# A change to a kernel

A Trainium2 kernel in raw Bass. Each change is traced through the code before it is run; then its result is given, and at the end why.

## The inputs

From the reference program:

~~~python
kernel_name = 'mk_xattn_ffn_d2_seqx_r8_e70cd4'
~~~

The reference program's inputs, by name, type and shape:

~~~text
x: float32 [8, 128, 128]
ctx_1024: float32 [8, 128, 128]
mask_BxSxS2_ik1: int32 [8, 128, 128]
mask_1x1xSxS2_ik1: int32 [1, 1, 128, 128]
L0_xattn_Wq: float32 [128, 128]
L0_xattn_Wk: float32 [128, 128]
L0_xattn_Wv: float32 [128, 128]
L0_xattn_Wo: float32 [128, 128]
L0_ffn_w_gate: float32 [512, 128]
L0_ffn_w_up: float32 [512, 128]
L0_ffn_w_down: float32 [128, 512]
L1_xattn_Wq: float32 [8, 8]
L1_xattn_Wk: float32 [8, 8]
L1_xattn_Wv: float32 [8, 8]
L1_xattn_Wo: float32 [128, 128]
L1_xattn_bo: float32 [128]
L1_ffn_W1: float32 [8, 256, 128]
L1_ffn_b1: float32 [8, 256]
L1_ffn_W2: float32 [8, 128, 256]
L1_ffn_b2: float32 [8, 128]
L1_ffn_Wg: float32 [8, 128]
L1_ffn_bg: float32 [8]
~~~

## The kernel

This version passes the check below. Parts that the changes do not touch are left out, as marked.

~~~python
from contextlib import ExitStack
import concourse.bass as bass
from concourse import mybir
F32 = mybir.dt.float32
BF16 = mybir.dt.bfloat16
I32 = mybir.dt.int32
ALU = mybir.AluOpType
ACT = mybir.ActivationFunctionType
AX = mybir.AxisListType
P = 128
NB = 8
H, DH = 16, 8
UNITS = 2 * NB
GROUPS = H // 2
PARTS = 6
HALF = 64
HROWS = PARTS * DH
ROWS = HALF + HROWS
MROWS = ROWS + 6
INNER = 512
E, HID = 8, 256
ZCH = E * HID // P
MASKED = -(2.0 ** 100)
KSLOTS = 5
EPS = 1e-5
ROUND = 12582912.0
QMAX = 127.0
ATTN_SCALE = (DH ** -0.5, P ** -0.5)
C_ID, C_IOTA, C_FROM1, C_FROM2 = 0, P, P + E, P + 1 + E
C_N = P + 2 + E
BANK = {"max": "A", "gate": "A", "up": "A", "y": "A", "exp": "B", "z": "B", "xT": "P", "q": "P", "fxT": "P",
        "mxT": "P", "kv": "X", "hT": "X", "down": "X", "logit": "X", "wm": "X", "qb": "Q", "qs": "Q",
        "pv": "O", "oT": "O", "aT": "O", "wo": "O"}
RING = {"A": 2, "B": 2, "P": 1, "X": 1, "Q": 1, "O": 1}
READERS = {"max": ("dve.max",), "gate": ("dve.z1",), "up": ("dve.up",), "y": ("dve.y",), "exp": ("act.exp",),
           "z": ("act.z",), "xT": ("act.xT",), "q": ("dve.rq",), "fxT": ("act.fxT",), "mxT": ("act.mxT",),
           "kv": ("dve.rk",), "hT": ("act.hT",), "down": ("dve.dn",), "logit": ("dve.lg",), "wm": ("dve.wm",),
           "qb": ("act.qb",), "qs": ("act.qs",), "pv": ("act.pv",), "oT": ("dve.at",), "aT": ("act.aT",),
           "wo": ("dve.wo",)}
UNIT_ORDER = ((0, 0), (0, 1), (0, 2), (0, 3), (0, 4), (0, 5), (0, 6), (1, 0), (0, 7), (1, 1), (1, 2),
              (1, 3), (1, 4), (1, 5), (1, 6), (1, 7))
ATTENTION = (
    ("dve.st", 1),
    ("dve.ag", 1, "dve.st"),
    ("pool.pw", 1, "dve.ag"),
    ("dve.nm", 1, "pool.pw"),
    ("pe.kv", 1),
    ("act.kh", 1, "pe.kv"),
    ("act.v", 1, "pe.kv"),
# ... lines 50 to 86 left out
STEPS = (
# ... lines 88 to 135 left out
ONCE = (
# ... lines 137 to 145 left out
ONCE_FOR = {(0, "pe.gate"): ("dve.wc",), (0, "pe.up"): ("dve.wc",), (0, "pe.down"): ("dve.wc",),
            (0, "dve.qc"): ("dve.wm",), (1, "pe.max"): ("pool.m1",), (1, "pe.y"): ("dve.bp",)}
TIME = {
# ... lines 149 to 173 left out
SLOTS = {"dve.nm": ((2, "pe.xT"),), "act.kh": ((2, "sp.ks"),), "act.v": ((KSLOTS, "pe.pv"),),
# ... lines 175 to 179 left out
LAYER_SLOTS = (
    {"dve.fn": ((2, "dve.xr"),), "dve.xr": ((2, "dve.xq"),), "dve.xq": ((2, "pe.fxT"),),
     "act.fxT": ((2, "pe.gate"), (2, "pe.up")), "act.th": ((1, "dve.z1"),), "dve.z1": ((1, "dve.up"),),
     "dve.up": ((2, "dve.hr"),), "dve.hr": ((1, "dve.hq"),), "dve.hq": ((2, "pe.hT"),), "act.hT": ((2, "pe.down"),)},
    {"dve.fn": ((2, "pe.mxT"),), "act.mxT": ((2, "pe.z"), (2, "pe.logit")), "act.z": ((2, "pe.y"),),
     "dve.y": ((2, "pool.sum"),), "pool.sum": ((2, "sp.out"),)},
)
ARRIVES = {"dve.st": (4.2, 7.2), "pe.kv": (5.0, 7.2), "dve.mk": (10.5, 10.5), "dve.ws": (12.0, 12.5, 13.0),
           "pool.m1": (13.5,), "pool.xb": (15.0,), "dve.bp": (16.0,), "pe.logit": (21.0,), "pe.xT": (5.0,)}
AFTER_LAYER0 = ("dve.st", "pool.xb")
LATENCY = 0.1
SAME = 0.03
PATIENCE = 0.01
START = (-36, -22, 2, -46, 42, 62, 14, 36, 63, 53, 102, 61, 36, 4, 44, -80)
BIAS = (
    {"dve.ws": 21, "pe.wm": 27, "dve.wm": -76, "dve.wa": -25, "dve.wb": -2, "dve.wc": -27, "pool.m1": 72,
     "dve.bp": 103, "dve.mk": 206, "dve.st": -36, "dve.ag": 3, "pool.pw": 163, "dve.nm": -12, "pe.kv": 75,
     "act.kh": 74, "act.v": 103, "dve.rk": 22, "pool.km": -15, "pool.kl": 41, "sp.ks": -36, "pe.xT": 26,
     "act.xT": 88, "pe.q": -127, "act.qh": 105, "dve.rq": -49, "pool.qm": -169, "pool.ql": -174,
     "pe.qs": -10, "act.qs": -193, "pe.max": -27, "dve.max": -24, "dve.m1": -114, "dve.mr": 38,
     "dve.m2": -157, "dve.m3": -14, "pe.qb": -112, "act.qb": 208, "pe.exp": -128, "act.exp": 12,
     "pe.pv": 35, "act.pv": -60, "pe.oT": -227, "dve.rd": 7, "dve.at": -147, "pe.aT": -35, "act.aT": -83,
     "pe.wo": -104, "dve.wo": -135, "dve.fs": 25, "dve.fa": -120, "pool.fp": 20, "dve.fn": -50,
     "dve.q0": -270, "dve.qa": -67, "dve.qi": 207, "dve.qc": -69, "dve.xr": 35, "dve.xq": 309,
     "pe.fxT": -26, "act.fxT": -89, "pe.gate": 18, "act.th": -26, "dve.z1": 55, "pe.up": 38, "dve.up": 152,
     "dve.h0": 42, "dve.h1": -186, "dve.h2": -13, "dve.h3": 44, "dve.hr": -29, "dve.hq": -109,
     "pe.hT": -149, "act.hT": -42, "pe.down": 39, "dve.dn": 23},
    {"pool.xb": -21, "dve.st": 76, "dve.ag": -117, "pool.pw": -44, "dve.nm": -106, "pe.kv": 170,
     "act.kh": 230, "act.v": 195, "dve.rk": -61, "pool.km": 27, "pool.kl": 24, "sp.ks": -208, "pe.xT": -78,
     "act.xT": -61, "pe.q": -67, "act.qh": -166, "dve.rq": -109, "pool.qm": -27, "pool.ql": -166,
     "pe.qs": 170, "act.qs": 84, "pe.max": -179, "dve.max": -60, "dve.m1": -109, "dve.mr": -126,
     "dve.m2": -125, "dve.m3": -236, "pe.qb": -35, "act.qb": -16, "pe.exp": 105, "act.exp": -28,
     "pe.pv": -69, "act.pv": -101, "pe.oT": 25, "dve.rd": 178, "dve.at": 95, "pe.aT": -21, "act.aT": -247,
     "pe.wo": -134, "dve.wo": -4, "dve.fs": -47, "dve.fa": -50, "pool.fp": -208, "dve.fn": -77,
     "pe.mxT": 165, "act.mxT": 73, "pe.logit": 57, "dve.lg": 257, "dve.t8": 34, "dve.td": -6,
     "dve.ti": -252, "dve.tc": 56, "act.e": -24, "dve.c1": 28, "dve.c2": -62, "dve.c3": -66, "dve.c4": -81,
     "dve.c5": -50, "pe.z": 73, "act.z": -89, "pe.y": 208, "dve.y": -160, "pool.sum": 175, "sp.out": 22},
)
def steps_of(n):
    return (ONCE if n == 0 else ()) + STEPS[UNIT_ORDER[n][0]]
def plan():
    number = {unit: n for n, unit in enumerate(UNIT_ORDER)}
    parts = [{s[0]: s[1] for s in ONCE + steps} for steps in STEPS]
    queues = {}
# ... lines 224 to 233 left out
    def ready(name, n, i, before):
        l, b = UNIT_ORDER[n]
        needs = [(s, n, -(-(i + 1) * parts[l][s] // parts[l][name]) - 1) for s in before]
        for ring, reader in SLOTS.get(name, ()):
            if n >= ring:
                needs.append((reader, n - ring, parts[0][reader] - 1))
        for ring, reader in LAYER_SLOTS[l].get(name, ()):
            if b >= ring:
                needs.append((reader, number[l, b - ring], parts[l][reader] - 1))
        if name in AFTER_LAYER0 and l == 1:
            needs.append(("dve.dn", number[0, b], 0))
        if b == 0:
            needs += [(s, 0, parts[0][s] - 1) for s in ONCE_FOR.get((l, name), ())]
        if name == "dve.bp" and i:
            needs.append((name, n, i - 1))
        if name.startswith("pe."):
            bank = BANK[name[3:]]
# ... lines 251 to 274 left out
        first, t, name, engine = best
# ... lines 276 to 283 left out
def build(nc, x, ctxT, mask0, mask0T, mask1, mask1T, w0q, w0kv, w0o, w1q, w1kv, w1o, bo,
# ... lines 285 to 288 left out
    def place(name, n):
        return n if name in in_attention else units[n][1] if name not in {s[0] for s in ONCE} else 0
    fills, before = {}, {}
# ... lines 292 to 296 left out
    with ExitStack() as ctx:
        def sb(name, shape, dt=F32):
            return ctx.enter_context(nc.sbuf_tensor(name, shape, dt))
        def sem(name):
            return ctx.enter_context(nc.semaphore(name))
        banks = {k: [ctx.enter_context(nc.psum_tensor(f"ps_{k}{i}", [P, 512], F32)) for i in range(RING[k])]
                 for k in "ABPQOX"}
        done = {name: sem("done_" + name.replace(".", "_")) for name in counts if not name.startswith("sp.")}
        def psum(name, u, i=0):
            return banks[BANK[name]][before[name, u, i][0]]
        def after(eng, step, u, i=None):
            eng.wait_ge(done[step], u * counts[step] + (counts[step] if i is None else i + 1))
        def ends(ins, step):
            ins.then_inc(done[step], 1)
        def wait_free(eng, name, u, i=0):
            last = before[name, u, i][1]
            if last is not None:
                for reader in READERS[last[0]]:
                    after(eng, reader, last[1], last[2])
        def wait_landed(eng, n):
            eng.wait_ge(ks_landed[n % 2], 16 * (n // 2 + 1))
# ... lines 318 to 320 left out
        m0_i = sb("m0_i", [P, NB, P], I32)
        m0T_i = sb("m0T_i", [P, NB, P], I32)
        m1_i = sb("m1_i", [P, P], I32)
        m1T_i = sb("m1T_i", [P, P], I32)
# ... lines 325 to 328 left out
        wq_sb = [sb(f"wq{l}_sb", [P, P]) for l in range(2)]
        wkv_sb = [sb(f"wkv{l}_sb", [P, 2 * P]) for l in range(2)]
        wo_sb = [sb(f"wo{l}_sb", [P, P]) for l in range(2)]
        bo_sb = sb("bo_sb", [P, P])
        wf_sb = sb("wf_sb", [P, 3, INNER])
# ... lines 334 to 338 left out
        w1_sb = sb("w1_sb", [P, ZCH, P])
        w2_sb = sb("w2_sb", [P, ZCH, P])
        b1_sb = sb("b1_sb", [P, ZCH])
        b2_sb = sb("b2_sb", [P, E * P])
        b2_f = sb("b2_f", [P, E * P])
        b2_h = sb("b2_h", [P, E * P], BF16)
        b2_p = sb("b2_p", [P, E * P], BF16)
        gT_sb = sb("gT_sb", [P, E])
        gb_sb = sb("gb_sb", [P, E])
        cst_sb = sb("cst_sb", [P, C_N])
        id_b = sb("id_b", [P, P], BF16)
        rows3 = sb("rows3", [P, P], BF16)
        ones = sb("ones", [P, P])
        ident = cst_sb[:, C_ID:C_ID + P]
        iota = cst_sb[:, C_IOTA:C_IOTA + E]
        st6 = sb("st6", [P, 4, NB, 6])
        mv = sb("mv", [P, 4, NB, 2])
        hv = sb("hv", [P, 4, NB, 1])
        ry = sb("ry", [P, 4, NB, 1])
        half = sb("half", [P, 1])
        xh = sb("xh", [P, 2, P])
        fh = sb("fh", [P, 2, 2, P])
        xT = sb("xT", [P, 2, P])
        qst = sb("qst", [P, 3, GROUPS, P], BF16)
        kst = sb("kst", [P, 2, 2, GROUPS, P], BF16)
        qr = sb("qr", [P, 2, P])
        kr = sb("kr", [P, 2, P])
# ... lines 366 to 370 left out
        nm = sb("nm", [P, 2, H])
# ... lines 372 to 376 left out
        fs = sb("fs", [P, NB, 16])
        xr = sb("xr", [P, 2, P])
        xq = sb("xq", [P, 2, P], BF16)
        xqT = sb("xqT", [P, 2, P], BF16)
        th = sb("th", [P, INNER])
        z1 = sb("z1", [P, INNER])
        z2 = sb("z2", [P, 2, INNER])
        hr = sb("hr", [P, INNER])
        hq = sb("hq", [P, 2, INNER], BF16)
        hqT = sb("hqT", [P, 2, 4, P], BF16)
        mxT = sb("mxT", [P, 2, P])
        lg = sb("lg", [P, NB, 4, E])
        top_i = sb("top_i", [P, NB, E], mybir.dt.uint32)
        ls = sb("ls", [P, NB, 12])
        comb = sb("comb", [P, NB, E])
        hid = sb("hid", [P, 2, ZCH, P])
        yc = sb("yc", [P, 2, E, P])
        out_sb = sb("out_sb", [P, 2, P])
        s_cst, s_x0, s_x, s_ctx0, s_ctx, s_wq, s_wkv, s_w1, s_wo, s_b2, s_moe = [sem(n + "_in") for n in (
            "cst", "x0", "x", "ctx0", "ctx", "w0q", "w0kv", "w1", "w0o", "b2", "moe")]
        s_mask, s_mask1 = [sem("mask0_in"), sem("mask0T_in")], [sem("mask1_in"), sem("mask1T_in")]
        s_wf = [sem(f"wf_in{k}") for k in range(3)]
        zeros_ready, ones_ready, id_ready = sem("zeros_ready"), sem("ones_ready"), sem("id_ready")
        bank_zero, last_out_ready, last_sum = sem("bank_zero"), sem("last_out_ready"), sem("last_sum")
        ks_landed = [sem("ks_landed0"), sem("ks_landed1")]
        s_out = [sem("out_stored0"), sem("out_stored1")]
        var_ready, small_ready = sem("var_ready"), sem("small_ready")
        sum_ready = sem("sum_ready")
        def q_parts(n, first, parts):
            st = qst[:, n % 3, :, :].rearrange("p g (j c) -> p (g j) c", j=2)
            return st[:, :, first * DH:(first + parts) * DH].rearrange("p h (c r) -> p h c r", c=parts)
        def k_part(n, odd, part):
            base = kst[:, n % 2, :, :, :]
            row = [list(d) for d in base.ap][0]
            at = base.offset + (2 * part + odd) * DH
            return bass.AP(base.tensor, at, [row, [P, GROUPS], [GROUPS * P + HALF, 2], [1, DH]])
        def k_copies(n, odd, j, first=0, parts=3):
            st = kst[:, n % 2, j, :, HALF * j:HALF * j + HROWS].rearrange("p g (c t r) -> p g c t r", c=3, t=2)
            return st[:, :, first:first + parts, odd, :]
        def grp(ap):
            return ap.rearrange("p (h r) -> p h r", h=H)
        def copies(ap, parts):
            return grp(ap).unsqueeze(2).broadcast_to([P, H, parts, DH])
        def by_pair(ap):
            return ap.rearrange("p (g j r) -> p g j r", g=GROUPS, j=2)
        def key_copies(ap, j, parts):
            return by_pair(ap)[:, :, j, :].unsqueeze(2).broadcast_to([P, GROUPS, parts, DH])
        def head_max(n):
            st = qst[:, n % 3, :, ROWS:MROWS].rearrange("p g (j c) -> p g j c", j=2)
            return st, mx[:, n % 2, :].rearrange("p (g j) -> p g j", j=2), nm[:, n % 2, :].rearrange(
                "p (g j) -> p g j", j=2)
        block = ctx.enter_context(nc.Block())
        @block.sync
        def _(sp):
            sp.dma_start(x_sb[:, 0, :], x[0]).then_inc(s_x0, 16)
            sp.dma_start(cst_sb[:, :], cst).then_inc(s_cst, 16)
            sp.dma_start(x_sb[:, 1:NB, :], x[1:NB].rearrange("b t d -> t b d")).then_inc(s_x, 16)
            sp.dma_start(m0_i[:, :, :], mask0.rearrange("b q k -> q b k")).then_inc(s_mask[0], 16)
            sp.dma_start(m0T_i[:, :, :], mask0T).then_inc(s_mask[1], 16)
            sp.dma_start(wo_sb[0][:, :], w0o).then_inc(s_wo, 16)
            for k, src in enumerate((wg, wu, wd)):
                sp.dma_start(wf_sb[:, k, :], src).then_inc(s_wf[k], 16)
            sp.dma_start(m1_i[:, :], mask1).then_inc(s_mask1[0], 16)
            sp.dma_start(m1T_i[:, :], mask1T).then_inc(s_mask1[1], 16)
            for dst, src in ((wq_sb[1], w1q), (wkv_sb[1], w1kv), (wo_sb[1], w1o),
                             (bo_sb, bo.partition_broadcast(P))):
                sp.dma_start(dst[:, :], src).then_inc(s_w1, 16)
            sp.dma_start(b2_sb[0:3, :], mb2.partition_broadcast(3)).then_inc(s_b2, 16)
            sp.dma_start(w1_sb[:, :, :], m1T).then_inc(s_moe, 16)
            sp.dma_start(w2_sb[:, :, :], m2T).then_inc(s_moe, 16)
            sp.dma_start(b1_sb[:, :], mb1).then_inc(s_moe, 16)
            sp.dma_start(gT_sb[:, :], gT).then_inc(s_moe, 16)
            sp.dma_start(gb_sb[:, :], gb.partition_broadcast(P)).then_inc(s_moe, 16)
            for name, n, _ in order["sp"]:
                b = units[n][1]
                if name == "ks":
                    after(sp, "pool.kl", n)
                    if n >= KSLOTS:
                        after(sp, "pe.exp", n - KSLOTS)
                    if n >= 2:
                        wait_landed(sp, n - 2)
                    sp.dma_start_transpose(kblk[:, n % KSLOTS, :, :, :].rearrange("p j g k -> p (j g) k"),
                                           kst[:, n % 2, :, :, :].rearrange("p j g c -> p (j g c)")
                                           ).then_inc(ks_landed[n % 2], 16)
                if name == "out":
                    if b < NB - 1:
                        after(sp, "pool.sum", b)
                    else:
                        sp.wait_ge(last_out_ready, 1)
                    sp.dma_start(out[b], out_sb[:, b % 2, :]).then_inc(s_out[b % 2], 16)
            for stored in s_out:
                sp.wait_ge(stored, 8 * NB)
        @block.gpsimd
        def _(pool):
            zeros = lambda ap: pool.memset(ap.bitcast(F32), 0.0)
            small, sums = [0], [0]
            def power(k, b, step, u):
                pool.tensor_scalar(hv[:, k, b, 0:1], mv[:, k, b, 1:2], EPS, None, ALU.add).then_inc(var_ready, 1)
                small[0] += 1
                pool.wait_ge(var_ready, small[0])
                ends(pool.tensor_tensor(ry[:, k, b, :], hv[:, k, b, 0:1], half[:, :], ALU.pow), step)
            def sum_part(ins):
                ins.then_inc(sum_ready, 1)
                sums[0] += 1
                pool.wait_ge(sum_ready, sums[0])
            pool.memset(half[:, :], -0.5).then_inc(small_ready, 1)
            for i in range(2):
                zeros(kst[:, i, :, :, :]).then_inc(small_ready, 1)
            zeros(qst[:, 0, :, :])
            pool.wait_ge(small_ready, 3)
            for i in range(2):
                for j in range(2):
                    pool.memset(kst[:, i, j, :, ROWS + 3 * j:ROWS + 3 * j + 3], 1.0).then_inc(zeros_ready, 1)
            pool.memset(v_sb[:, :, :, DH:DH + 1], 1.0).then_inc(zeros_ready, 1)
            pool.memset(ones[:, :], 1.0).then_inc(ones_ready, 1)
            pool.memset(rows3[:, :], 0.0).then_inc(small_ready, 1)
            pool.memset(b2_p[:, :], 0.0)
            zeros(qst[:, 1:3, :, :]).then_inc(zeros_ready, 1)
            pool.wait_ge(small_ready, 4)
            pool.memset(rows3[0:3, :], 1.0).then_inc(ones_ready, 1)
            for name, n, i in order["pool"]:
                l, b = units[n]
                if name == "pw":
                    after(pool, "dve.ag", n)
                    power(2 * l, b, "pool.pw", n)
                if name == "fp":
                    after(pool, "dve.fa", n)
                    power(2 * l + 1, b, "pool.fp", n)
                if name == "km":
                    after(pool, "dve.rk", n)
                    for j in range(2):
                        ins = pool.tensor_copy(k_copies(n, 0, j, 1, 2), key_copies(kr[:, n % 2, :], j, 2))
                    ends(ins, "pool.km")
                if name == "kl":
                    after(pool, "pool.km", n)
                    ends(pool.tensor_tensor(k_part(n, 0, 0), by_pair(kr[:, n % 2, :]), k_part(n, 0, 1),
                                            ALU.subtract), "pool.kl")
                if name == "qm":
                    after(pool, "dve.rq", n)
                    ends(pool.tensor_copy(q_parts(n, 3, 2), copies(qr[:, n % 2, :], 2)), "pool.qm")
                if name == "ql":
                    after(pool, "pool.qm", n)
                    ends(pool.tensor_tensor(q_parts(n, 5, 1)[:, :, 0, :], grp(qr[:, n % 2, :]),
                                            q_parts(n, 3, 1)[:, :, 0, :], ALU.subtract), "pool.ql")
                if name == "m1":
                    for src in s_mask1:
                        pool.wait_ge(src, 16)
                    pool.tensor_scalar(m1_b[:, :], m1_i[:, :], 0.0, MASKED, ALU.is_equal, ALU.mult)
                    ends(pool.tensor_scalar(m1T_b[:, :], m1T_i[:, :], 0.0, MASKED, ALU.is_equal, ALU.mult), "pool.m1")
                if name == "xb":
                    if b == 0:
                        pool.wait_ge(s_w1, 64)
                    after(pool, "dve.dn", b)
                    ends(pool.tensor_tensor(xb_sb[:, b, :], x_sb[:, b, :], bo_sb[:, :], ALU.add), "pool.xb")
# ... lines 531 to 539 left out
        def _(pe):
            def maxima_scores(n, i):
                l, b = units[n]
                if i == 0:
                    after(pe, "act.qs", n)
                    wait_landed(pe, n)
                    if l == 0:
                        after(pe, "dve.mk", b)
                    elif b == 0:
                        after(pe, "pool.m1", 0)
                wait_free(pe, "max", n, i)
                o = psum("max", n, i)
                m = (m0_b[:, b, :] if l == 0 else m1_b[:, :]).unsqueeze(1).broadcast_to([P, 4, P])
                pe.matmul(o[:, :].rearrange("p (h k) -> p h k", h=4), id_b[:, :], m, start=True, stop=False)
                for g in (2 * i, 2 * i + 1):
                    mm = pe.matmul(o[:, 256 * (g % 2):256 * (g % 2) + 256].rearrange("p (j k) -> p j k", j=2),
                                   qT[0:ROWS, n % 2, g, :], kblk[0:ROWS, n % KSLOTS, :, g, :],
                                   start=False, stop=(g % 2 == 1))
                ends(mm, "pe.max")
            def shifted_scores(n, i):
                l, b = units[n]
                if i == 0:
                    after(pe, "act.qb", n)
                wait_free(pe, "exp", n, i)
                o = psum("exp", n, i)
                m = (m0T_b[:, b, :] if l == 0 else m1T_b[:, :]).unsqueeze(1).broadcast_to([P, 4, P])
                pe.matmul(o[:, :].rearrange("p (h k) -> p h k", h=4), id_b[:, :], m, start=True, stop=False)
                for h in range(4 * i, 4 * i + 4):
                    mm = pe.matmul(o[:, P * (h % 4):P * (h % 4 + 1)], kblk[0:MROWS, n % KSLOTS, h % 2, h // 2, :],
                                   qmT[0:MROWS, n % 2, h // 2, :], start=False, stop=(h % 4 == 3))
                ends(mm, "pe.exp")
            def turn(name, u, src, idn, dt=F32):
                wait_free(pe, name, u)
                o = psum(name, u)
                o = o[:, 0:P] if dt == F32 else o[:, 0:P // 2].bitcast(BF16)
                ends(pe.transpose(o, src, idn), "pe." + name)
            def stack(name, n, rows):
                wait_free(pe, name, n)
                o = psum(name, n)[:, :].bitcast(BF16)
                for g in range(GROUPS):
                    mm = pe.transpose(o[0:rows, g * P:(g + 1) * P], qst[:, n % 3, g, 0:rows], id_b[:, :])
                ends(mm, "pe." + name)
            pe.wait_ge(s_cst, 16)
            pe.wait_ge(id_ready, 1)
            for name, n, i in order["pe"]:
                l, b = units[n]
                if name == "kv":
                    if n == 0:
                        pe.wait_ge(s_wkv, 16)
# ... lines 589 to 591 left out
                    if (l, b) == (1, 0):
                        pe.wait_ge(s_w1, 64)
                    wait_free(pe, "kv", n)
                    ends(pe.matmul(psum("kv", n)[:, 0:2 * P], ctx_sb[:, b, :], wkv_sb[l][:, :], start=True, stop=True),
                         "pe.kv")
                if name == "xT":
                    after(pe, "dve.nm", n)
                    turn("xT", n, xh[:, n % 2, :], ident)
                if name == "q":
                    if n == 0:
                        pe.wait_ge(s_wq, 16)
                    if (l, b) == (1, 0):
                        pe.wait_ge(s_w1, 64)
                    after(pe, "act.xT", n)
                    wait_free(pe, "q", n)
                    ends(pe.matmul(psum("q", n)[:, 0:P], xT[:, n % 2, :], wq_sb[l][:, :], start=True, stop=True), "pe.q")
                if name == "qs":
                    after(pe, "pool.ql", n)
                    stack("qs", n, ROWS)
                if name == "max": maxima_scores(n, i)
                if name == "qb":
                    after(pe, "dve.m3", n)
                    stack("qb", n, MROWS)
                if name == "exp": shifted_scores(n, i)
                if name == "pv":
                    after(pe, "act.v", n)
                    after(pe, "act.exp", n)
                    wait_free(pe, "pv", n)
                    if n == 0:
                        pe.wait_ge(bank_zero, 1)
# ... lines 622 to 627 left out
                if name == "oT":
                    after(pe, "act.pv", n)
                    wait_free(pe, "oT", n)
                    o = psum("oT", n)
                    for g in range(4):
# ... lines 633 to 637 left out
                if name == "wo":
                    if n == 0:
                        pe.wait_ge(s_wo, 16)
                    after(pe, "act.aT", n)
                    wait_free(pe, "wo", n)
                    ends(pe.matmul(psum("wo", n)[:, 0:P], aT_sb[:, n % 2, :], wo_sb[l][:, :], start=True, stop=True),
                         "pe.wo")
                if name == "wm":
                    after(pe, "dve.ws", 0)
                    pe.wait_ge(ones_ready, 1)
                    wait_free(pe, "wm", 0)
                    ends(pe.matmul(psum("wm", 0)[:, 0:3], ones[:, :], wf_sum[:, :], start=True, stop=True), "pe.wm")
                if name == "fxT":
# ... lines 651 to 660 left out
                if name == "hT":
                    after(pe, "dve.hq", b)
                    wait_free(pe, "hT", b)
                    o = psum("hT", b)[:, 0:256].bitcast(BF16)
                    for c in range(4):
                        mm = pe.transpose(o[:, c * P:(c + 1) * P], hq[:, b % 2, c * P:(c + 1) * P], id_b[:, :])
                    ends(mm, "pe.hT")
                if name == "down":
                    if b == 0:
                        after(pe, "dve.wc", 0, 2)
                    after(pe, "act.hT", b)
                    wait_free(pe, "down", b)
                    for c in range(4):
                        mm = pe.matmul(psum("down", b)[:, 0:P], hqT[:, b % 2, c, :], wf_q[:, 2, c * P:(c + 1) * P],
# ... lines 675 to 679 left out
                if name == "logit":
                    if b == 0:
                        pe.wait_ge(s_moe, 80)
                    after(pe, "act.mxT", b)
                    wait_free(pe, "logit", b)
                    ends(pe.matmul(psum("logit", b)[:, 0:E], mxT[:, b % 2, :], gT_sb[:, :], start=True, stop=True),
                         "pe.logit")
                if name == "z":
                    if b == 0 and i == 0:
                        pe.wait_ge(s_moe, 80)
                    if i == 0:
                        after(pe, "act.mxT", b)
# ... lines 692 to 696 left out
                if name == "y":
                    if b == 0 and i == 0:
                        after(pe, "dve.bp", 0)
                        pe.wait_ge(ones_ready, 2)
                    wait_free(pe, "y", b, i)
                    o = psum("y", b, i)
# ... lines 703 to 710 left out
        def _(act):
            def evacuate(step, dst, src):
                ends(act.activation(dst, src, ACT.Copy), step)
            def words(step, dst, src):
                ends(act.copy(dst.rearrange("p g k -> p (g k)").bitcast(I32), src.bitcast(I32)), step)
            act.dma_start(wkv_sb[0][:, :], w0kv).then_inc(s_wkv, 16)
            act.dma_start(ctx_sb[:, 0, :], ctxT[:, 0, :]).then_inc(s_ctx0, 16)
            act.dma_start(wq_sb[0][:, :], w0q).then_inc(s_wq, 16)
            act.dma_start(ctx_sb[:, 1:NB, :], ctxT[:, 1:NB, :]).then_inc(s_ctx, 16)
            for name, n, i in order["act"]:
                l, b = units[n]
                if name == "kh":
                    after(act, "pe.kv", n)
                    if n >= 2:
                        wait_landed(act, n - 2)
                    else:
                        act.wait_ge(zeros_ready, 5)
                    for j in range(2):
                        ins = act.activation(k_copies(n, 1, j), key_copies(psum("kv", n)[:, 0:P], j, 3), ACT.Copy)
                    ends(ins, "act.kh")
                if name == "v":
                    after(act, "pe.kv", n)
                    if n >= KSLOTS:
                        after(act, "pe.pv", n - KSLOTS)
                    else:
                        act.wait_ge(zeros_ready, 5)
                    evacuate("act.v", v_sb[:, n % KSLOTS, :, 0:DH],
                             psum("kv", n)[:, P:2 * P].rearrange("p (h d) -> p h d", h=H))
                if name == "xT":
                    after(act, "pe.xT", n)
                    if n >= 2:
                        after(act, "pe.q", n - 2)
                    evacuate("act.xT", xT[:, n % 2, :], psum("xT", n)[:, 0:P])
                if name == "qh":
                    after(act, "pe.q", n)
                    if n >= 3:
                        after(act, "pe.qb", n - 3)
                    elif n:
                        act.wait_ge(zeros_ready, 6)
                    else:
                        act.wait_ge(zeros_ready, 5)
                    evacuate("act.qh", q_parts(n, 0, 3), copies(psum("q", n)[:, 0:P], 3))
                if name == "qs":
                    after(act, "pe.qs", n)
                    if n >= 2:
                        after(act, "pe.max", n - 2)
                    words("act.qs", qT[0:ROWS, n % 2, :, :], psum("qs", n)[0:ROWS, :])
                if name == "qb":
                    after(act, "pe.qb", n)
# ... lines 760 to 806 left out
                if name == "z":
                    if b == 0 and i == 0:
                        act.wait_ge(s_moe, 80)
                    after(act, "pe.z", b, i)
                    if b >= 2 and i == 0:
# ... lines 812 to 817 left out
        def _(dve):
            last = [0]
            def last_part(ins):
                last[0] += 1
                ins.then_inc(last_sum, 1)
                dve.wait_ge(last_sum, last[0])
            def weight_means():
                after(dve, "pe.wm", 0)
                last_part(dve.tensor_scalar(wf_mean[:, :], psum("wm", 0)[:, 0:3], 1.0 / (P * INNER), EPS,
                                            ALU.mult, ALU.max))
                dve.reciprocal(wf_inv[:, :], wf_mean[:, :])
                dve.tensor_scalar(wf_gu[:, 0:1], wf_mean[:, 0:1], 0.5 / QMAX, None, ALU.mult)
                ends(dve.tensor_scalar(wf_gu[:, 1:2], wf_mean[:, 0:1], wf_mean[:, 1:2], 0.5 / QMAX / QMAX,
                                       ALU.mult, ALU.mult), "dve.wm")
            def bias_part(i):
                r3 = lambda ap: ap[0:3, :]
                sel = (C_FROM1, C_FROM2)[i // 2 % 2]
                if i == 0:
                    dve.wait_ge(s_b2, 16)
                    dve.wait_ge(ones_ready, 2)
                else:
                    after(dve, "dve.bp", 0, i - 1)
                src = b2_sb if i < 2 else b2_f
                if i == 4:
                    ends(dve.tensor_copy(r3(b2_p), r3(b2_f)), "dve.bp")
                elif i % 2 == 0:
                    ends(dve.tensor_copy(r3(b2_h), r3(src)), "dve.bp")
# ... lines 845 to 847 left out
            def sum_last(i):
                b, e = NB - 1, 4 * i
                y = yc[:, b % 2, :, :]
                after(dve, "dve.y", b, i)
                last_part(dve.tensor_tensor(y[:, e:e + 2, :], y[:, e:e + 2, :], y[:, e + 2:e + 4, :], ALU.add))
                last_part(dve.tensor_tensor(y[:, e, :], y[:, e, :], y[:, e + 1, :], ALU.add))
                if i == 0:
                    last_part(dve.tensor_tensor(y[:, 0, :], y[:, 0, :], x_sb[:, b, :], ALU.add))
                else:
                    dve.wait_ge(s_out[b % 2], 16 * (b // 2))
                    dve.tensor_tensor(out_sb[:, b % 2, :], y[:, 0, :], y[:, 4, :], ALU.add).then_inc(last_out_ready, 1)
            dve.wait_ge(s_cst, 16)
            dve.tensor_copy(id_b[:, :], ident).then_inc(id_ready, 1)
            dve.memset(banks["O"][0][:, :], 0.0).then_inc(bank_zero, 1)
            for name, n, i in order["dve"]:
                l, b = units[n]
                f = lambda c: fs[:, b, c:c + 1]
                L = lambda c: lg[:, b, c, :]
                s = lambda c: ls[:, b, c:c + 1]
                if name == "st":
                    if l == 1:
                        after(dve, "dve.dn", b)
                    elif b < 2:
                        dve.wait_ge(s_x if b else s_x0, 16)
                    ends(dve.bn_stats(st6[:, 2 * l, b, :], x_sb[:, b, :]), "dve.st")
                if name == "ag":
                    after(dve, "dve.st", n)
                    ends(dve.bn_aggr(mv[:, 2 * l, b, :], st6[:, 2 * l, b, :]), "dve.ag")
                if name == "nm":
                    after(dve, "pool.pw", n)
                    if n >= 2:
                        after(dve, "pe.xT", n - 2)
                    ends(dve.tensor_scalar(xh[:, n % 2, :], x_sb[:, b, :], mv[:, 2 * l, b, 0:1], ry[:, 2 * l, b, :],
                                           ALU.subtract, ALU.mult), "dve.nm")
                if name == "mk":
                    if b == 0:
                        for src in s_mask:
                            dve.wait_ge(src, 16)
                    dve.tensor_scalar(m0_b[:, b, :], m0_i[:, b, :], 0.0, MASKED, ALU.is_equal, ALU.mult)
                    ends(dve.tensor_scalar(m0T_b[:, b, :], m0T_i[:, b, :], 0.0, MASKED, ALU.is_equal, ALU.mult), "dve.mk")
                if name == "rk":
                    after(dve, "act.kh", n)
                    after(dve, "act.v", n)
                    if n >= 2:
                        after(dve, "pool.kl", n - 2)
                    ends(dve.tensor_tensor(by_pair(kr[:, n % 2, :]), by_pair(psum("kv", n)[:, 0:P]), k_part(n, 1, 0),
                                           ALU.subtract), "dve.rk")
# ... lines 895 to 947 left out
                    ends(dve.tensor_tensor(x_sb[:, b, :], psum("wo", n)[:, 0:P], res, ALU.add), "dve.wo")
# ... lines 949 to 992 left out
                    ends(dve.scalar_tensor_tensor(out=z1[:, :], in0=th[:, :], scalar=1.0, in1=psum("gate", b)[:, :],
                                                  op0=ALU.add, op1=ALU.mult), "dve.z1")
# ... lines 995 to 999 left out
                    ends(dve.tensor_tensor(z2[:, b % 2, :], z1[:, :], psum("up", b)[:, :], ALU.mult), "dve.up")
# ... lines 1001 to 1026 left out
                    ends(dve.scalar_tensor_tensor(out=x_sb[:, b, :], in0=psum("down", b)[:, 0:P], scalar=f(13),
                                                  in1=x_sb[:, b, :], op0=ALU.mult, op1=ALU.add), "dve.dn")
                if name == "lg":
                    after(dve, "pe.logit", b)
                    if b == 0:
                        dve.wait_ge(s_moe, 80)
                    ends(dve.tensor_tensor(L(0), psum("logit", b)[:, 0:E], gb_sb[:, :], ALU.add), "dve.lg")
                if name == "t8":
# ... lines 1035 to 1073 left out
                if name == "ws":
                    dve.wait_ge(s_wf[i], 16)
                    ends(dve.tensor_reduce(wf_sum[:, i:i + 1], wf_sb[:, i, :], AX.X, ALU.add,
                                           apply_absolute_value=True), "dve.ws")
# ... lines 1078 to 1089 left out
_ORDER = ["x", "ctxT", "mask0", "mask0T", "mask1", "mask1T", "w0q", "w0kv", "w0o", "w1q", "w1kv", "w1o", "bo",
          "wg", "wu", "wd", "m1T", "mb1", "m2T", "mb2", "gT", "gb", "cst"]
def kernel(**inputs):
# ... lines 1093 to 1096 left out
    def per_head(w):
        big = np.zeros((P, P), w.dtype)
        for h in range(H):
            big[h * DH:(h + 1) * DH, h * DH:(h + 1) * DH] = w.T
        return big
# ... lines 1102 to 1133 left out
    for name in _ORDER:
        v = np.ascontiguousarray(data[name])
        arrays[f"in_{name}"] = v
        args.append(nc.dram_tensor(f"in_{name}", v.shape, mybir.dt.from_np(v.dtype), kind="ExternalInput").ap())
    args.append(nc.dram_tensor("out_y", (NB, P, P), F32, kind="ExternalOutput").ap())
# ... lines 1139 to 1142 left out
~~~

## The check

Each version is built for the chip and then run in the instruction-level simulator with its race detector on. The run must end, and the outputs must be finite and agree with the reference within bounds. A version can fail by a data race, a semaphore race, a deadlock, NaN or inf, wrong values, a read of memory that it has not written, or a refusal by the build. The simulator fills memory that was never written with NaN and refuses most reads of bytes that still belong to an earlier tile.

## Change 1, to the kernel above

~~~diff
--- before.py
+++ after.py
@@ -37,8 +37,8 @@
            "kv": ("dve.rk",), "hT": ("act.hT",), "down": ("dve.dn",), "logit": ("dve.lg",), "wm": ("dve.wm",),
            "qb": ("act.qb",), "qs": ("act.qs",), "pv": ("act.pv",), "oT": ("dve.at",), "aT": ("act.aT",),
            "wo": ("dve.wo",)}
-UNIT_ORDER = ((0, 0), (0, 1), (0, 2), (0, 3), (0, 4), (0, 5), (0, 6), (1, 0), (0, 7), (1, 1), (1, 2),
-              (1, 3), (1, 4), (1, 5), (1, 6), (1, 7))
+UNIT_ORDER = ((0, 0), (0, 1), (0, 2), (0, 3), (0, 4), (0, 5), (1, 0), (0, 6), (1, 1), (1, 2), (0, 7), (1, 3),
+              (1, 4), (1, 5), (1, 6), (1, 7))
 ATTENTION = (
     ("dve.st", 1),
     ("dve.ag", 1, "dve.st"),
@@ -190,30 +190,10 @@
 LATENCY = 0.1
 SAME = 0.03
 PATIENCE = 0.01
-START = (-36, -22, 2, -46, 42, 62, 14, 36, 63, 53, 102, 61, 36, 4, 44, -80)
+START = (0, 10, 20, 30, 40, 50, 60, 70, 80, 90, 100, 110, 120, 130, 140, 150)
 BIAS = (
-    {"dve.ws": 21, "pe.wm": 27, "dve.wm": -76, "dve.wa": -25, "dve.wb": -2, "dve.wc": -27, "pool.m1": 72,
-     "dve.bp": 103, "dve.mk": 206, "dve.st": -36, "dve.ag": 3, "pool.pw": 163, "dve.nm": -12, "pe.kv": 75,
-     "act.kh": 74, "act.v": 103, "dve.rk": 22, "pool.km": -15, "pool.kl": 41, "sp.ks": -36, "pe.xT": 26,
-     "act.xT": 88, "pe.q": -127, "act.qh": 105, "dve.rq": -49, "pool.qm": -169, "pool.ql": -174,
-     "pe.qs": -10, "act.qs": -193, "pe.max": -27, "dve.max": -24, "dve.m1": -114, "dve.mr": 38,
-     "dve.m2": -157, "dve.m3": -14, "pe.qb": -112, "act.qb": 208, "pe.exp": -128, "act.exp": 12,
-     "pe.pv": 35, "act.pv": -60, "pe.oT": -227, "dve.rd": 7, "dve.at": -147, "pe.aT": -35, "act.aT": -83,
-     "pe.wo": -104, "dve.wo": -135, "dve.fs": 25, "dve.fa": -120, "pool.fp": 20, "dve.fn": -50,
-     "dve.q0": -270, "dve.qa": -67, "dve.qi": 207, "dve.qc": -69, "dve.xr": 35, "dve.xq": 309,
-     "pe.fxT": -26, "act.fxT": -89, "pe.gate": 18, "act.th": -26, "dve.z1": 55, "pe.up": 38, "dve.up": 152,
-     "dve.h0": 42, "dve.h1": -186, "dve.h2": -13, "dve.h3": 44, "dve.hr": -29, "dve.hq": -109,
-     "pe.hT": -149, "act.hT": -42, "pe.down": 39, "dve.dn": 23},
-    {"pool.xb": -21, "dve.st": 76, "dve.ag": -117, "pool.pw": -44, "dve.nm": -106, "pe.kv": 170,
-     "act.kh": 230, "act.v": 195, "dve.rk": -61, "pool.km": 27, "pool.kl": 24, "sp.ks": -208, "pe.xT": -78,
-     "act.xT": -61, "pe.q": -67, "act.qh": -166, "dve.rq": -109, "pool.qm": -27, "pool.ql": -166,
-     "pe.qs": 170, "act.qs": 84, "pe.max": -179, "dve.max": -60, "dve.m1": -109, "dve.mr": -126,
-     "dve.m2": -125, "dve.m3": -236, "pe.qb": -35, "act.qb": -16, "pe.exp": 105, "act.exp": -28,
-     "pe.pv": -69, "act.pv": -101, "pe.oT": 25, "dve.rd": 178, "dve.at": 95, "pe.aT": -21, "act.aT": -247,
-     "pe.wo": -134, "dve.wo": -4, "dve.fs": -47, "dve.fa": -50, "pool.fp": -208, "dve.fn": -77,
-     "pe.mxT": 165, "act.mxT": 73, "pe.logit": 57, "dve.lg": 257, "dve.t8": 34, "dve.td": -6,
-     "dve.ti": -252, "dve.tc": 56, "act.e": -24, "dve.c1": 28, "dve.c2": -62, "dve.c3": -66, "dve.c4": -81,
-     "dve.c5": -50, "pe.z": 73, "act.z": -89, "pe.y": 208, "dve.y": -160, "pool.sum": 175, "sp.out": 22},
+    {},
+    {},
 )
 def steps_of(n):
     return (ONCE if n == 0 else ()) + STEPS[UNIT_ORDER[n][0]]
@@ -356,6 +336,7 @@
         hv = sb("hv", [P, 4, NB, 1])
         ry = sb("ry", [P, 4, NB, 1])
         half = sb("half", [P, 1])
+        warm = sb("warm", [P, 1])
         xh = sb("xh", [P, 2, P])
         fh = sb("fh", [P, 2, 2, P])
         xT = sb("xT", [P, 2, P])
@@ -394,13 +375,14 @@
         out_sb = sb("out_sb", [P, 2, P])
         s_cst, s_x0, s_x, s_ctx0, s_ctx, s_wq, s_wkv, s_w1, s_wo, s_b2, s_moe = [sem(n + "_in") for n in (
             "cst", "x0", "x", "ctx0", "ctx", "w0q", "w0kv", "w1", "w0o", "b2", "moe")]
-        s_mask, s_mask1 = [sem("mask0_in"), sem("mask0T_in")], [sem("mask1_in"), sem("mask1T_in")]
+        s_mask, s_mask1 = [sem(f"mask0{k}_in{i}") for i in range(2) for k in ("", "T")], [sem("mask1_in"), sem("mask1T_in")]
         s_wf = [sem(f"wf_in{k}") for k in range(3)]
         zeros_ready, ones_ready, id_ready = sem("zeros_ready"), sem("ones_ready"), sem("id_ready")
         bank_zero, last_out_ready, last_sum = sem("bank_zero"), sem("last_out_ready"), sem("last_sum")
         ks_landed = [sem("ks_landed0"), sem("ks_landed1")]
         s_out = [sem("out_stored0"), sem("out_stored1")]
-        var_ready, small_ready = sem("var_ready"), sem("small_ready")
+        var_ready, small_ready, half_ready = sem("var_ready"), sem("small_ready"), sem("half_ready")
+        kst_zero, qst_zero, b2_zero = sem("kst_zero"), sem("qst_zero"), sem("b2_zero")
         sum_ready = sem("sum_ready")
         def q_parts(n, first, parts):
             st = qst[:, n % 3, :, :].rearrange("p g (j c) -> p (g j) c", j=2)
@@ -431,22 +413,31 @@
             sp.dma_start(x_sb[:, 0, :], x[0]).then_inc(s_x0, 16)
             sp.dma_start(cst_sb[:, :], cst).then_inc(s_cst, 16)
             sp.dma_start(x_sb[:, 1:NB, :], x[1:NB].rearrange("b t d -> t b d")).then_inc(s_x, 16)
-            sp.dma_start(m0_i[:, :, :], mask0.rearrange("b q k -> q b k")).then_inc(s_mask[0], 16)
-            sp.dma_start(m0T_i[:, :, :], mask0T).then_inc(s_mask[1], 16)
-            sp.dma_start(wo_sb[0][:, :], w0o).then_inc(s_wo, 16)
-            for k, src in enumerate((wg, wu, wd)):
-                sp.dma_start(wf_sb[:, k, :], src).then_inc(s_wf[k], 16)
-            sp.dma_start(m1_i[:, :], mask1).then_inc(s_mask1[0], 16)
-            sp.dma_start(m1T_i[:, :], mask1T).then_inc(s_mask1[1], 16)
-            for dst, src in ((wq_sb[1], w1q), (wkv_sb[1], w1kv), (wo_sb[1], w1o),
-                             (bo_sb, bo.partition_broadcast(P))):
-                sp.dma_start(dst[:, :], src).then_inc(s_w1, 16)
-            sp.dma_start(b2_sb[0:3, :], mb2.partition_broadcast(3)).then_inc(s_b2, 16)
-            sp.dma_start(w1_sb[:, :, :], m1T).then_inc(s_moe, 16)
-            sp.dma_start(w2_sb[:, :, :], m2T).then_inc(s_moe, 16)
-            sp.dma_start(b1_sb[:, :], mb1).then_inc(s_moe, 16)
-            sp.dma_start(gT_sb[:, :], gT).then_inc(s_moe, 16)
-            sp.dma_start(gb_sb[:, :], gb.partition_broadcast(P)).then_inc(s_moe, 16)
+            def masks(part, first, last):
+                sp.dma_start(m0_i[:, first:last, :], mask0[first:last].rearrange("b q k -> q b k")
+                             ).then_inc(s_mask[2 * part], 16)
+                sp.dma_start(m0T_i[:, first:last, :], mask0T[:, first:last, :]).then_inc(s_mask[2 * part + 1], 16)
+            def later_loads(n):
+                if n == 0:
+                    sp.dma_start(wo_sb[0][:, :], w0o).then_inc(s_wo, 16)
+                if n == 1:
+                    masks(1, 2, NB)
+                    for k, src in enumerate((wg, wu, wd)):
+                        sp.dma_start(wf_sb[:, k, :], src).then_inc(s_wf[k], 16)
+                if n == 2:
+                    sp.dma_start(m1_i[:, :], mask1).then_inc(s_mask1[0], 16)
+                    sp.dma_start(m1T_i[:, :], mask1T).then_inc(s_mask1[1], 16)
+                    for dst, src in ((wq_sb[1], w1q), (wkv_sb[1], w1kv), (wo_sb[1], w1o),
+                                     (bo_sb, bo.partition_broadcast(P))):
+                        sp.dma_start(dst[:, :], src).then_inc(s_w1, 16)
+                    sp.dma_start(b2_sb[0:3, :], mb2.partition_broadcast(3)).then_inc(s_b2, 16)
+                if n == 3:
+                    sp.dma_start(w1_sb[:, :, :], m1T).then_inc(s_moe, 16)
+                    sp.dma_start(w2_sb[:, :, :], m2T).then_inc(s_moe, 16)
+                    sp.dma_start(b1_sb[:, :], mb1).then_inc(s_moe, 16)
+                    sp.dma_start(gT_sb[:, :], gT).then_inc(s_moe, 16)
+                    sp.dma_start(gb_sb[:, :], gb.partition_broadcast(P)).then_inc(s_moe, 16)
+            masks(0, 0, 2)
             for name, n, _ in order["sp"]:
                 b = units[n][1]
                 if name == "ks":
@@ -458,6 +449,7 @@
                     sp.dma_start_transpose(kblk[:, n % KSLOTS, :, :, :].rearrange("p j g k -> p (j g) k"),
                                            kst[:, n % 2, :, :, :].rearrange("p j g c -> p (j g c)")
                                            ).then_inc(ks_landed[n % 2], 16)
+                    later_loads(n)
                 if name == "out":
                     if b < NB - 1:
                         after(sp, "pool.sum", b)
@@ -479,21 +471,20 @@
                 ins.then_inc(sum_ready, 1)
                 sums[0] += 1
                 pool.wait_ge(sum_ready, sums[0])
-            pool.memset(half[:, :], -0.5).then_inc(small_ready, 1)
-            for i in range(2):
-                zeros(kst[:, i, :, :, :]).then_inc(small_ready, 1)
-            zeros(qst[:, 0, :, :])
-            pool.wait_ge(small_ready, 3)
-            for i in range(2):
-                for j in range(2):
-                    pool.memset(kst[:, i, j, :, ROWS + 3 * j:ROWS + 3 * j + 3], 1.0).then_inc(zeros_ready, 1)
+            pool.memset(half[:, :], -0.5).then_inc(half_ready, 1)
             pool.memset(v_sb[:, :, :, DH:DH + 1], 1.0).then_inc(zeros_ready, 1)
             pool.memset(ones[:, :], 1.0).then_inc(ones_ready, 1)
             pool.memset(rows3[:, :], 0.0).then_inc(small_ready, 1)
-            pool.memset(b2_p[:, :], 0.0)
+            for i in range(2):
+                pool.wait_ge(kst_zero, i + 1)
+                for j in range(2):
+                    pool.memset(kst[:, i, j, :, ROWS + 3 * j:ROWS + 3 * j + 3], 1.0).then_inc(zeros_ready, 1)
             zeros(qst[:, 1:3, :, :]).then_inc(zeros_ready, 1)
-            pool.wait_ge(small_ready, 4)
-            pool.memset(rows3[0:3, :], 1.0).then_inc(ones_ready, 1)
+            pool.wait_ge(half_ready, 1)
+            def late_constants():
+                pool.memset(b2_p[:, :], 0.0).then_inc(b2_zero, 1)
+                pool.wait_ge(small_ready, 1)
+                pool.memset(rows3[0:3, :], 1.0).then_inc(ones_ready, 1)
             for name, n, i in order["pool"]:
                 l, b = units[n]
                 if name == "pw":
@@ -511,6 +502,8 @@
                     after(pool, "pool.km", n)
                     ends(pool.tensor_tensor(k_part(n, 0, 0), by_pair(kr[:, n % 2, :]), k_part(n, 0, 1),
                                             ALU.subtract), "pool.kl")
+                    if n == 0:
+                        late_constants()
                 if name == "qm":
                     after(pool, "dve.rq", n)
                     ends(pool.tensor_copy(q_parts(n, 3, 2), copies(qr[:, n % 2, :], 2)), "pool.qm")
@@ -579,8 +572,6 @@
                 for g in range(GROUPS):
                     mm = pe.transpose(o[0:rows, g * P:(g + 1) * P], qst[:, n % 3, g, 0:rows], id_b[:, :])
                 ends(mm, "pe." + name)
-            pe.wait_ge(s_cst, 16)
-            pe.wait_ge(id_ready, 1)
             for name, n, i in order["pe"]:
                 l, b = units[n]
                 if name == "kv":
@@ -595,6 +586,8 @@
                     ends(pe.matmul(psum("kv", n)[:, 0:2 * P], ctx_sb[:, b, :], wkv_sb[l][:, :], start=True, stop=True),
                          "pe.kv")
                 if name == "xT":
+                    if n == 0:
+                        pe.wait_ge(s_cst, 16)
                     after(pe, "dve.nm", n)
                     turn("xT", n, xh[:, n % 2, :], ident)
                 if name == "q":
@@ -606,6 +599,8 @@
                     wait_free(pe, "q", n)
                     ends(pe.matmul(psum("q", n)[:, 0:P], xT[:, n % 2, :], wq_sb[l][:, :], start=True, stop=True), "pe.q")
                 if name == "qs":
+                    if n == 0:
+                        pe.wait_ge(id_ready, 1)
                     after(pe, "pool.ql", n)
                     stack("qs", n, ROWS)
                 if name == "max": maxima_scores(n, i)
@@ -717,6 +712,8 @@
             act.dma_start(ctx_sb[:, 0, :], ctxT[:, 0, :]).then_inc(s_ctx0, 16)
             act.dma_start(wq_sb[0][:, :], w0q).then_inc(s_wq, 16)
             act.dma_start(ctx_sb[:, 1:NB, :], ctxT[:, 1:NB, :]).then_inc(s_ctx, 16)
+            act.wait_ge(half_ready, 1)
+            act.activation(warm[:, :], half[:, :], ACT.Exp)
             for name, n, i in order["act"]:
                 l, b = units[n]
                 if name == "kh":
@@ -724,7 +721,7 @@
                     if n >= 2:
                         wait_landed(act, n - 2)
                     else:
-                        act.wait_ge(zeros_ready, 5)
+                        act.wait_ge(zeros_ready, 2 * n + 3)
                     for j in range(2):
                         ins = act.activation(k_copies(n, 1, j), key_copies(psum("kv", n)[:, 0:P], j, 3), ACT.Copy)
                     ends(ins, "act.kh")
@@ -733,7 +730,7 @@
                     if n >= KSLOTS:
                         after(act, "pe.pv", n - KSLOTS)
                     else:
-                        act.wait_ge(zeros_ready, 5)
+                        act.wait_ge(zeros_ready, 1)
                     evacuate("act.v", v_sb[:, n % KSLOTS, :, 0:DH],
                              psum("kv", n)[:, P:2 * P].rearrange("p (h d) -> p h d", h=H))
                 if name == "xT":
@@ -748,7 +745,7 @@
                     elif n:
                         act.wait_ge(zeros_ready, 6)
                     else:
-                        act.wait_ge(zeros_ready, 5)
+                        act.wait_ge(qst_zero, 1)
                     evacuate("act.qh", q_parts(n, 0, 3), copies(psum("q", n)[:, 0:P], 3))
                 if name == "qs":
                     after(act, "pe.qs", n)
@@ -834,7 +831,7 @@
                 sel = (C_FROM1, C_FROM2)[i // 2 % 2]
                 if i == 0:
                     dve.wait_ge(s_b2, 16)
-                    dve.wait_ge(ones_ready, 2)
+                    dve.wait_ge(b2_zero, 1)
                 else:
                     after(dve, "dve.bp", 0, i - 1)
                 src = b2_sb if i < 2 else b2_f
@@ -856,8 +853,10 @@
                 else:
                     dve.wait_ge(s_out[b % 2], 16 * (b // 2))
                     dve.tensor_tensor(out_sb[:, b % 2, :], y[:, 0, :], y[:, 4, :], ALU.add).then_inc(last_out_ready, 1)
-            dve.wait_ge(s_cst, 16)
-            dve.tensor_copy(id_b[:, :], ident).then_inc(id_ready, 1)
+            zeros = lambda ap: dve.memset(ap.bitcast(F32), 0.0)
+            zeros(kst[:, 0, :, :, :]).then_inc(kst_zero, 1)
+            zeros(qst[:, 0, :, :]).then_inc(qst_zero, 1)
+            zeros(kst[:, 1, :, :, :]).then_inc(kst_zero, 1)
             dve.memset(banks["O"][0][:, :], 0.0).then_inc(bank_zero, 1)
             for name, n, i in order["dve"]:
                 l, b = units[n]
@@ -873,6 +872,9 @@
                 if name == "ag":
                     after(dve, "dve.st", n)
                     ends(dve.bn_aggr(mv[:, 2 * l, b, :], st6[:, 2 * l, b, :]), "dve.ag")
+                    if n == 0:
+                        dve.wait_ge(s_cst, 16)
+                        dve.tensor_copy(id_b[:, :], ident).then_inc(id_ready, 1)
                 if name == "nm":
                     after(dve, "pool.pw", n)
                     if n >= 2:
@@ -880,8 +882,8 @@
                     ends(dve.tensor_scalar(xh[:, n % 2, :], x_sb[:, b, :], mv[:, 2 * l, b, 0:1], ry[:, 2 * l, b, :],
                                            ALU.subtract, ALU.mult), "dve.nm")
                 if name == "mk":
-                    if b == 0:
-                        for src in s_mask:
+                    if b in (0, 2):
+                        for src in s_mask[b:b + 2]:
                             dve.wait_ge(src, 16)
                     dve.tensor_scalar(m0_b[:, b, :], m0_i[:, b, :], 0.0, MASKED, ALU.is_equal, ALU.mult)
                     ends(dve.tensor_scalar(m0T_b[:, b, :], m0T_i[:, b, :], 0.0, MASKED, ALU.is_equal, ALU.mult), "dve.mk")
~~~

### Trace

1. The diff, hunk by hunk.
 - UNIT_ORDER: (1,0) becomes unit 6, (0,6) unit 7, (0,7) unit 10; START is linear, BIAS empty.
 - New `warm` [P,1]. `s_mask` grows to four semaphores; new ones are `half_ready`, `kst_zero`, `qst_zero`, `b2_zero`.
 - SP: masks split into b 0..1 and 2..7; the other loads move behind ks 0, 1, 2, 3.
 - Pool: zeroing of `kst` and `qst` slot 0 leaves; `zeros_ready` is reordered; `late_constants` runs after kl 0.
 - PE: waits on `s_cst` and `id_ready` move to xT 0 and qs 0.
 - ACT: a warm-up Exp; lower thresholds on `zeros_ready`.
 - DVE: bp waits on `b2_zero`; zero memsets added; the `id_b` copy moves behind ag 0; mk waits at b 0 and 2.

2. Unit order. Each (1,b) still comes after (0,b): (0,6) is 7 against 14, (0,7) is 10 against 15. Attention waits use n and layer waits use b, both increasing. `fills, before` and the queues are derived from the same list, and `ready` states the ring distances from it. No printed line hard-codes an old unit number.

3. Semaphores of the masks. The comprehension gives [mask0_in0, mask0T_in0, mask0_in1, mask0T_in1]. `masks(0, 0, 2)` uses entries 0 and 1; `masks(1, 2, NB)` uses 2 and 3. DVE takes `s_mask[0:2]` at b=0 and `s_mask[2:4]` at b=2. Each semaphore receives one 16. Shapes are [P,2,P] and [P,6,P] on both sides. For b=1 and b=3..7 the wait was made by the earlier mk on DVE, provided mk runs in order of b; the plan decides that, and its body is partly left out.

4. Does `zeros_ready` still mean what ACT assumes? Pool increments in order: v ones 1; kst slot 0, j=0,1: 2, 3; kst slot 1: 4, 5; qst 1:3: 6. act.v waits 1, right. act.kh waits 2n+3: 3 for n=0, 5 for n=1, exactly its own slot. qh for n=1,2 waits 6. These increments come from one strict-FIFO engine, which the Trainium skill states for GpSimd, and each core takes its shares in order, so completions follow that order too. The thresholds hold.

5. Zeroing from DVE. `kst_zero` reaches 1 after slot 0 and 2 after slot 1; Pool does `pool.wait_ge(kst_zero, i + 1)` before putting ones in slot i. Those ones raise `zeros_ready`, which ACT awaits, then act.kh, dve.rk, pool.km, pool.kl, sp.ks. So the transpose that reads the whole slot is behind both the zeros and ones. Slot 0 of `qst` is closed by `act.wait_ge(qst_zero, 1)`, then qh, rq, qm, ql, pe.qs. The fp32 bitcast memsets are legal on VectorE in SBUF, with even counts.

6. Removed Pool waits. `half` is read by `power`; `pool.wait_ge(half_ready, 1)` precedes the loop. rows3 is zeroed, `small_ready` becomes 1, and `late_constants` waits for 1 before writing rows 0..2. `ones_ready` is 1 for `ones` and 2 for `rows3`, as pe.wm and pe.y expect. b2_p: Pool memset, `b2_zero`, bp part 0, and parts 1..4 each wait for the one before; pe.y waits for dve.bp. DVE loses its `ones_ready` wait, but printed bp lines do not read rows3 (three lines of bias_part are unseen).

7. ACT warm-up reads `half` after `half_ready`; `warm` has no reader and one writer. Pool raises it before any wait of its own, so ACT is not stuck.

8. Identity and constants. pe.kv does not use `ident`, so moving `s_cst` to xT 0 loses nothing there. `id_b` is written after DVE's own `s_cst` wait, and pe.qs 0 waits `id_ready`; max, qb and exp of unit 0 depend on qs 0. A later unit's qs or xT preceding unit 0's would break this, yet UNIT_ORDER puts unit 0 first.

9. Can deferred loads deadlock? Part 1 of the masks and the wf loads are issued after ks 1, hence after kl 1 and dve.rk 1. If mk 2 or ws stood before rk 1 on DVE, DVE would wait for ever. ARRIVES dates kv 1 at 7.2, mk at 10.5 and ws at 12, so rk 1 has about three microseconds of lead. `s_b2` and `s_w1` follow ks 2; bp is dated 16, and xb also needs dve.dn 0. `s_moe` follows ks 3, needed only in layer 1. wo 0 needs only ks 0.

10. The tight one is pool.m1. It waits `s_mask1`, issued after ks 2, which waits pool.kl 2. If Pool's queue holds m1 before kl 2, Pool waits for SP and SP for Pool. m1 belongs to ONCE, so to unit 0 with START 0, and is dated 13.5. Unit 2's kh waits for ks 0 (`"act.kh": ((2, "sp.ks"),)`), so kl 2 needs kl 0, a transpose, kh 2, rk 2, km 2. Starting from kv 0 at 5.0, with a DMA near two microseconds, kl 2 falls somewhere about 12 to 14. `ready` shows no dependence of m1 on ks 2 in its printed lines. TIME and the selection in plan are left out, so this order is not decided by what is shown; the question stays open as a possible hang.

11. Resources. Six semaphores net in Pool/DVE signalling and masks are added to roughly 125, against the 256 on the core, of which some are reserved. SBUF grows by one [P,1] tile, a small growth. PSUM is unchanged; `dve.memset(banks["O"][0]...)` and `bank_zero` remain.

12. Weighing. Every moved byte has a writer ordered before its reader: the riskiest new access is Pool's ones into `kst` over DVE's zeros, closed by `pool.wait_ge(kst_zero, i + 1)`. No race or unwritten read follows from the printed lines. The only serious candidate is the cycle between pool.m1 and ks 2, which depends on the unseen schedule. The forecast is a pass, with a hang as the main alternative.

Verdict before the run: it passes the check (chance of passing: 62 in 100).

### Result

The version deadlocked.

~~~text
DeadlockException: Deadlock detected!
simulate(): machine quiescent with 6 timeline(s) still parked — deadlock:
  Core 0: SP waits for PL, PL waits for SP.
  Core 0: SP is stuck at I-68 (EventSemaphore, just before kernel.py:449): done_pool_kl (Sem118) is 2 and must be >= 3. PL I-217 (TensorTensor, kernel.py:503) would add 1, but comes 8 instructions after I-204, where PL is stuck; 13 more instructions would add to it.
  Core 0: PL is stuck at I-204 (EventSemaphore, just before kernel.py:517): mask1_in (Sem209) is 0 and must be >= 16. SP I-70 (DMACopy, kernel.py:428) would add 16, but comes 2 instructions after I-68, where SP is stuck.
  Core 0: ACT is stuck at I-2785 (TensorCopy, kernel.py:710): done_pe_qs (Sem126) is 1 and must be >= 2. PE I-590 (Matmult, kernel.py:573) would add 1, but comes 8 instructions after I-582, where PE is stuck; 14 more instructions would add to it.
  Core 0: DVE is stuck at I-3669 (EventSemaphore, just before kernel.py:841): b2_in (Sem203) is 0 and must be >= 16. SP I-76 (DMACopy, kernel.py:433) would add 16, but comes 8 instructions after I-68, where SP is stuck.
  Core 0: PE is stuck at I-582 (EventSemaphore, just before kernel.py:573): done_pool_ql (Sem125) is 1 and must be >= 2. PL I-208 (TensorTensor, kernel.py:512) would add 1, but comes 3 instructions after I-204, where PL is stuck; 14 more instructions would add to it.
~~~

## Trying a fix

Step 10 found it: Pool's I-204 is m1's wait on `mask1_in` (0 of 16); kl 2 (I-217) stands behind it, while SP's I-68 needs `done_pool_kl` 3 before I-70. DVE waits on `b2_in` from the same `if n == 2:` group. That group needs an earlier place.

~~~diff
--- before.py
+++ after.py
@@ -425,5 +425,4 @@
                     for k, src in enumerate((wg, wu, wd)):
                         sp.dma_start(wf_sb[:, k, :], src).then_inc(s_wf[k], 16)
-                if n == 2:
                     sp.dma_start(m1_i[:, :], mask1).then_inc(s_mask1[0], 16)
                     sp.dma_start(m1T_i[:, :], mask1T).then_inc(s_mask1[1], 16)
~~~

The failed run reached I-68, so SP had passed ks 1 under the same queues. The mask1, w1 and b2 loads issued there no longer need kl 2, which frees m1, bp and xb. The MoE loads stay behind ks 3; unit 6, the first of layer 1, needs ks 4 through its kh slot, so they precede their readers. Counts and space are unchanged. The rest of the run is untested, so a hidden race remains the main risk. Chance of passing: 85 in 100.

The patched version passed the check.

The pass confirms that the cycle is gone: the mask1, w1 and `b2_sb` loads now follow ks 1, which the failed run had already passed under the same queues. It was not run on a chip. The patch gives up one unit of deferral for that group. Nothing in the printed part of `ready` ties mk 2, ws, m1 or bp to ks 1, so their order rests on the left-out parts of `plan` and on the run; each could be tied there to ks 1. The readers of the MoE loads are held back by the `act.kh` slot, which puts unit 6 behind ks 4.

## Why change 1 failed

The rule comes from the printed loops: each engine works through its own queue in order, so a load issued behind another engine's step must not be awaited in front of that step, or of a step that it needs. Before the change these loads stood ahead of SP's loop, before any wait of SP, so m1's wait on `mask1_in` could not close a cycle through SP wherever m1 stood in Pool's queue. A chip would hang too: the Trainium skill's page on debugging hangs names an unsatisfiable set of semaphore waits as a cause.

The trace in hindsight. Step 10 found the pair, pool.m1 against ks 2, and left it open; step 12 then forecast a pass, though it said that the cycle "depends on the unseen schedule". The printed code already pointed to the defect, although the entry for m1 in `ONCE` is left out: no need in `ready`, `SLOTS`, `LAYER_SLOTS` or `ONCE_FOR` as printed ties m1 to ks 2. In the printed lines, only dates such as the 13.5 in `ARRIVES` spoke against the cycle, and step 10's own 12 to 14 straddled that figure.

Step 9 dismissed bp with "bp is dated 16", though bp has the same gap and DVE was parked at its load. Whether bp would close a cycle by itself was not run. Step 9 also took mk and ws as safe by dates alone. For this plan the failed run bears that out, since SP got past ks 1; the dates themselves do not secure it.

To carry over. When a load is moved behind a wait on another engine's step and queue orders come from a planner, check that the planner has that dependence, directly or through other steps, for every step that waits on the load, or that the queues it built keep the order; an arrival estimate does not keep the order.
